# A change to a kernel

A Trainium2 kernel in Tile. Each change is traced through the code before it is run; then its result is given, and at the end why.

## The inputs

The reference program's inputs, by name, type and shape:

~~~text
x: float32 [8192, 32]
src: int32 [262144]
dst: int32 [262144]
edge_attr_32: float32 [262144, 32]
edge_attr_4: float32 [262144, 4]
edge_type_64: int32 [262144]
edge_weight: float32 [262144]
L0_gnn_weight: float32 [64, 32, 32]
L3_gnn_W1: float32 [32, 64]
L3_gnn_b1: float32 [64]
L3_gnn_W2: float32 [64, 256]
L3_gnn_b2: float32 [256]
L3_gnn_si_w0: float32 [8, 8]
L3_gnn_si_w1: float32 [8, 8]
~~~

## The kernel

This version passes the check below. Parts that the changes do not touch are left out, as marked.

~~~python
from contextlib import ExitStack
import numpy as np
import concourse.bacc as bacc
import concourse.bass as bass
import concourse.tile as tile
from concourse import mybir
from concourse._compat import with_exitstack
from concourse.bass_utils import run_bass_kernel_spmd
from concourse.masks import make_identity
FP = mybir.dt.float32
BF = mybir.dt.bfloat16
I32 = mybir.dt.int32
AF = mybir.ActivationFunctionType
OP = mybir.AluOpType
AX = mybir.AxisListType
PSUM = bass.MemoryType.PSUM
DRAM = bass.MemoryType.DRAM
P = 128
N = 8192
E = 262144
D = 32
R = 64
NB = N // P
# ... lines 24 to 27 left out
TT = E // P
GT = 8
GG = TT // GT
WS = N // GG
WT = 32
LC = 8
NC = E // P
TG = 4
# ... lines 36 to 44 left out
BC = 16
CH = 64
CC = 512
NCC = P * D // CC
def ready(c):
    return min(GG, 4 * (LC * (c + 1) - 1) + 5)
# ... lines 51 to 53 left out
def plan():
# ... lines 55 to 62 left out
    for g in range(GG):
# ... lines 64 to 66 left out
        while due >= 1:
            if job is None:
# ... lines 69 to 82 left out
    if job is not None:
        out[-1][4] = True
    return out
class Flow:
# ... lines 87 to 89 left out
    def after(self, *marks):
        for sem, n in filter(None, marks):
            if self.seen.get(id(sem), 0) < n:
                self.e.wait_ge(sem, n)
                self.seen[id(sem)] = n
        return self.e
    def mark(self, ins):
        ins.then_inc(self.sem, 1)
        self.n += 1
        self.seen_self = self.n
        return (self.sem, self.n)
# ... lines 101 to 107 left out
    def mark(self):
        return (self.sem, self.n)
MS = 64
# ... lines 111 to 116 left out
WIN = 48
# ... lines 118 to 121 left out
def in_order(ctx: ExitStack, tc, x, a, w0, w1, b1, w2, si, keep):
# ... lines 123 to 136 left out
    for name, dt in (("src", I32), ("row", I32), ("rel", FP)):
# ... lines 138 to 140 left out
    sb("iota_s", [P, P])
# ... lines 142 to 145 left out
    sb("small", [P, 8])
    sb("lnf", [P, 3, LC * D])
    sb("lns", [P, 4, LC])
    sb("arena", [P, AW])
    m["bank"] = pool.tile([P, 8, 512], FP, name="bank")
    res = keep.tile([P, NB, D], FP, name="x_a")
    m["x_a"] = res
# ... lines 153 to 156 left out
def raw_layers(tc, x, a, w0, w1, b1, w2, si, m, bad):
    nc = tc.nc
    PE, V, A, G, S = (Flow(tc, e, n) for e, n in ((nc.tensor, "pe"), (nc.vector, "dve"), (nc.scalar, "act"),
                                                  (nc.gpsimd, "pool"), (nc.sync, "sp")))
    bank, arena = m["bank"], m["arena"]
    x_a, x_b, src, row, rel = (m[k] for k in ("x_a", "x_b", "src", "row", "rel"))
    ident, shift, stack, small = (m[k] for k in ("ident", "shift", "stack", "small"))
    iota_s = m["iota_s"]
    ytab, xtab, hist, cmat = (m[k] for k in ("ytab", "xtab", "hist", "cmat"))
    amat = [m["amat0"], m["amat1"]]
    class Carve:
        def __init__(self, at=0):
            self.at = at
        def __call__(self, *shape, dt=FP, parts=P):
            n = int(np.prod(shape))
            words = n // {BF: 2, U8: 4}.get(dt, 1)
# ... lines 173 to 188 left out
    def own(f, ins):
        mk = f.mark(ins)
        f.after(mk)
        return mk
# ... lines 193 to 207 left out
    oh = cut(4, GT // 2, P, 2, dt=BF)
    xp = cut(4, GT, 3, D, dt=BF)
    win = cut(WIN, D)
# ... lines 211 to 216 left out
    nxt = cut(TT, dt=I32)
# ... lines 218 to 236 left out
    iota = bank[:, 7, 0:P]
# ... lines 238 to 240 left out
    dsti = rel.bitcast(I32)
# ... lines 242 to 246 left out
    nxt_in = load(A, "ld_nxt", nxt, a["nxt"])
# ... lines 248 to 252 left out
    g2 = G.mark(G.e.iota(base, pattern=[[WS, GG], [0, GT]], base=-WS, channel_multiplier=0))
    g0 = G.mark(G.e.iota(iota_s, pattern=[[1, P]], base=0, channel_multiplier=0,
# ... lines 255 to 263 left out
    own(G, G.e.affine_select(out=mask, in_=mask, compare_op=OP.is_ge, fill=0.0, base=0,
                             pattern=[[0, 16], [-8, 16]], channel_multiplier=1))
    g4 = G.mark(G.e.affine_select(out=mask, in_=mask, compare_op=OP.is_ge, fill=0.0, base=7,
                                  pattern=[[0, 16], [8, 16]], channel_multiplier=-1))
    nm = G.mark(G.e.iota(node, pattern=[[1, 64]], base=0, channel_multiplier=64,
                         allow_small_or_imprecise_dtypes=True))
    eps, ok = small[:, 0:1], small[:, 2:6]
    V.e.memset(eps, EPS)
    V.e.memset(small[:, 1:2], 1.0)
    V.after(g0)
    V.e.tensor_copy(m["iota_b"], iota_s[:, 0:16])
    pair = m["pair"]
    own(V, V.e.tensor_copy(pair, iota_s[:, :, None].to_broadcast([P, P, 2])))
    V.e.tensor_copy(iota, pair.rearrange("p c r -> p (c r)").bitcast(FP))
# ... lines 278 to 281 left out
    own(V, V.e.memset(small[:, 6:8], 0.0))
    begun = {}
    def beginnings():
        bf, xi = base.rearrange("p g t -> p (g t)"), x_a.rearrange("p d f -> p (d f)").bitcast(I32)
        V.after(dst_in, g2)
        own(V, V.e.tensor_tensor(bf, dsti, bf, op=OP.subtract))
        own(V, V.e.tensor_scalar(xi, bf, 15, None, op0=OP.bitwise_and))
        own(V, V.e.tensor_copy(lo_b.rearrange("p (n t g) -> p n t g", t=GT, g=16),
                               xi.rearrange("p (n g t) -> p n t g", t=GT, g=16)))
        own(V, V.e.tensor_scalar(xi, bf, 4, None, op0=OP.arith_shift_right))
# ... lines 292 to 294 left out
        own(V, V.e.tensor_tensor(nxt, dsti, nxt, op=OP.is_gt))
        V.e.tensor_reduce(ok[:, 2:3], nxt, AX.X, OP.max)
        own(V, V.e.tensor_copy(rel, bf))
# ... lines 298 to 313 left out
        for k in range(8):
# ... lines 315 to 323 left out
            cm = own(V, V.e.tensor_reduce(c16[:, 2 * k:2 * k + 2, :], ev, AX.X, OP.add))
            yield
        S.after(cm)
        hm = h_ld.add(S.e.dma_start(hist[2:GG + 2].rearrange("(s g) h c -> (g h) s c", s=16), c16))
        yield
        S.after(hm)
# ... lines 330 to 350 left out
        own(V, V.e.tensor_copy(small[:, 7:8], bank[:, 6, 0:1]))
        own(V, V.e.tensor_scalar(idx, pre[:, 1 - f, :], small[:, 7:8], None, op0=OP.add))
# ... lines 353 to 366 left out
        own(V, V.e.tensor_reduce(ok[:, 3:4], pre[:, f, :], AX.X, OP.max))
        V.e.tensor_reduce(ok[:, 0:1], rel, AX.X, OP.max)
        own(V, V.e.tensor_reduce(ok[:, 1:2], rel, AX.X, OP.min))
# ... lines 370 to 372 left out
        om = V.mark(V.e.tensor_scalar(ok[:, 3:4], ok[:, 3:4], float(MS), ok[:, 2:3], op0=OP.is_gt, op1=OP.max))
# ... lines 374 to 376 left out
        PE.after(om)
        pm = PE.mark(PE.e.matmul(bank[0:1, 6, 8:9], ok[:, 3:4], small[:, 1:2], start=True, stop=True))
# ... lines 379 to 389 left out
    for j in range(NB // 4):
        for c in range(4):
            if busy:
                busy = next(rest, 0) is None
            u = (4 * j + c) % NY
            ld = y_ld[u]
            for h in range(2):
# ... lines 397 to 406 left out
                freed[b] = Q.mark(Q.e.tensor_copy(o, yp) if Q is V else Q.e.activation(o, yp, AF.Copy))
# ... lines 408 to 410 left out
    x_in = load(S, "ld_x", x_a, x.rearrange("(d p) f -> p d f", p=P))
# ... lines 412 to 437 left out
    def normalize(l, c, acc, pm, x_in, x_out, x3=None, more=None):
        ds = slice(c * LC, (c + 1) * LC)
        y, yc, sq = (lnf[:, k].rearrange("p (d f) -> p d f", f=D) for k in range(3))
        V.after(pm, ln_last[0])
        read = own(V, V.e.tensor_add(y, acc.rearrange("p (d f) -> p d f", f=D), x_in[:, ds, :]))
        if more is not None:
            own(V, V.e.tensor_add(y, y, more[:, ds, :]))
        own(V, V.e.tensor_reduce(lns[:, 0], y, AX.X, OP.add))
        own(V, V.e.tensor_scalar(lns[:, 1], lns[:, 0], 1.0 / D, None, op0=OP.mult))
        vm = V.mark(V.e.tensor_sub(yc, y, lns[:, 1, :, None].to_broadcast([P, LC, D])))
        A.after(vm)
        V.after(A.mark(A.e.activation(sq, yc, AF.Square)))
        A.after(V.mark(V.e.tensor_reduce(lns[:, 2], sq, AX.X, OP.add)))
        V.after(A.mark(A.e.activation(lns[:, 0], lns[:, 2], AF.Sqrt, bias=eps, scale=1.0 / D)))
        own(V, V.e.reciprocal(lns[:, 3], lns[:, 0]))
        xo = x_out[:, ds, :]
        ln_last[0] = V.mark(V.e.tensor_tensor(xo, yc, lns[:, 3, :, None].to_broadcast([P, LC, D]), op=OP.mult))
        if x3 is not None:
            r1, r2 = y, sq
            V.after(ln_last[0])
            own(V, V.e.tensor_copy(x3[:, ds, 0:D], xo))
            own(V, V.e.tensor_sub(r1, xo, x3[:, ds, 0:D]))
            own(V, V.e.tensor_copy(x3[:, ds, D:2 * D], r1))
            own(V, V.e.tensor_sub(r2, r1, x3[:, ds, D:2 * D]))
            ln_last[0] = V.mark(V.e.tensor_copy(x3[:, ds, 2 * D:], r2))
        if l == 2:
            S.after(ln_last[0])
            x_st.add(S.e.dma_start(xtab.rearrange("(d p) f -> p d f", p=P)[:, ds, :], xo))
        return read
    def windows(c, acc, free):
        d0 = c * LC
        todo = []
        for j in [0, 1, 2, 3, -2, -1, 4]:
            lo, hi = 0, LC
# ... lines 472 to 477 left out
        nw = win.shape[1] // 4
        wv = win.rearrange("p (d j) f -> p d j f", j=4)
# ... lines 480 to 487 left out
        for n, (j, lo, hi, g0) in enumerate(pieces):
            ins = PE.e.matmul(acc[:, lo * D:hi * D].rearrange("p (d f) -> p d f", f=D),
# ... lines 490 to 497 left out
    def one_hot(o, t, n):
        return V.e.tensor_tensor(o, iota[:, None, :].to_broadcast([P, n, P]),
                                 rel[:, t:t + n, None].to_broadcast([P, n, P]), op=OP.is_equal)
# ... lines 501 to 507 left out
        V.e.tensor_scalar(holdi, srci, 7, None, op0=OP.arith_shift_right)
        own(V, V.e.tensor_tensor(key, key, node[:, :, None].to_broadcast([P, 64, MS]), op=OP.subtract))
        own(V, V.e.tensor_scalar(key, key, 0.0, 1000.0, op0=OP.not_equal, op1=OP.mult))
        own(V, V.e.tensor_scalar(srci, srci, 127, None, op0=OP.bitwise_and))
# ... lines 512 to 536 left out
    def matrices(i):
# ... lines 538 to 550 left out
        for q in range(4):
# ... lines 552 to 555 left out
            for j in range(4):
                for h in range(2):
                    hs_ = slice(64 * h, 64 * h + 64)
# ... lines 559 to 589 left out
    def load1(n, *more):
        c, z = items[n]
        k, before = slot_of(n)
        S.after(stored[8 * c + 6], stored[8 * c + 7], used1.get(before), *more)
        land1[n] = m_ld[k].add(S.e.dma_start(slot1[k], amat[c // 16][c % 16, z, 0:P * 2048].rearrange("(p w) -> p w", w=2048)))
    def pump():
        while loaded[0] < n_in + 5:
# ... lines 597 to 599 left out
            if made < 8 * (c + 1) or (before is not None and before >= 0 and before not in used1):
# ... lines 601 to 604 left out
    def products(n, acc, first, last):
# ... lines 606 to 609 left out
        for s in range(8):
            q = s % 4
            ins = PE.e.matmul(acc[q * D:(q + 1) * D, :].rearrange("p (u h j) -> p u h j", h=2, j=4),
                              x_b[:, 8 * z + s, :], mv[:, s], start=(first and s < 4), stop=(last and s >= 4),
# ... lines 614 to 616 left out
    def take(dest, acc, pm, *free):
        A.after(pm, *free)
        return A.mark(A.e.activation(dest.rearrange("p (u j h) -> p u h j", h=2, j=4),
                                     acc.rearrange("p (u h j) -> p u h j", h=2, j=4), AF.Copy))
# ... lines 621 to 643 left out
    def layer1(g):
        ended = []
        while order1 and order1[0][0] == g:
            _, c, z, first, last, h = order1.pop(0)
            n = n_in - len(order1) - 1
            PE.after(acc_free[0])
            pm = products(n, bank[:, 6, 256 * h:256 * (h + 1)], first, last)
            pump()
            if last:
# ... lines 653 to 668 left out
    def widen(c, ks=range(4)):
# ... lines 670 to 673 left out
        for k in ks:
            o = ring[k].rearrange("p (u r) -> p u r", r=64)
            ms = []
            for e, F in enumerate((V, A)):
                us = slice(SHARE[e], SHARE[e + 1])
                F.after(land[32 + c], ring_free[k])
                src_, dst_ = v[:, us, 64 * k:64 * (k + 1)], o[:, us, :]
                ms.append(F.mark(F.e.activation(dst_, src_, AF.Copy) if F is A else F.e.tensor_copy(dst_, src_)))
            cast[c].append(ms)
    def early_counts(g):
# ... lines 684 to 689 left out
        elif 4 <= k < 12:
            q, u = (k - 4) // 4, slice((k - 4) % 4 * 32, (k - 4) % 4 * 32 + 32)
# ... lines 692 to 698 left out
    NO = 4
    oh_free = [None] * NO
    agg_free = [freed[0], freed[0]]
    G.after(r0, *y_done)
    V.after(*y_done)
    own(V, V.e.tensor_copy(rel_b, rel))
# ... lines 705 to 707 left out
    done = 0
    per = 4
    AHEAD = 12
# ... lines 711 to 714 left out
    def fetch_rows(g, h, let):
        if g < GG:
            G.after(let)
            gathers(ytab, row, g * GT // WT, g * GT % WT + h * GT // 2, GT // 2)
            if h == 1:
                landed[g] = under_way[-1]
# ... lines 721 to 728 left out
        own(V, V.e.tensor_scalar(pi, xv.bitcast(I32), upper16, None, op0=OP.bitwise_and))
        V.e.tensor_copy(part[0], tf(x_ps))
        taken[k][g % 4] = own(V, V.e.tensor_tensor(r, xv, x_ps, op=OP.subtract))
        own(V, V.e.tensor_scalar(pi, r.bitcast(I32), upper16, None, op0=OP.bitwise_and))
# ... lines 733 to 735 left out
    def bank_out(n):
        V.after(sums_of[per * n + per - 1])
        agg_free[n % 2] = vm = V.mark(V.e.tensor_reduce(
            win[:, per * n % WIN:per * n % WIN + per, :], bank[:, n % 2, 0:per * 3 * D].rearrange("p (g c f) -> p g f c", c=3, f=D),
            AX.X, OP.add))
        return vm
    prev_parts = [None]
    for g in range(AHEAD):
        for h in range(2):
            fetch_rows(g, h, None)
    for g in range(GG + 2):
        if g >= 2 and (g - 2) % per == per - 1:
            vm = bank_out((g - 2) // per)
            while done < NB // LC and ready(done) <= g - 1:
                acc = bank[:, (g - 2) // per % 2, 0:LC * D]
                agg_free[(g - 2) // per % 2] = vm = normalize(0, done, acc, windows(done, acc, (vm,)), x_a, x_b)
                normed[done] = ln_last[0]
                done += 1
        if g >= GG:
            continue
        h, bk, c = g % NO, (g // per) % 2, g % per
# ... lines 757 to 759 left out
        pairs(oh[:, h], P, rel_b[:, g * GT:(g + 1) * GT])
        PE.after(parts(g))
        if c == 0:
            PE.after(agg_free[bk])
        for t in range(GT):
            ins = PE.e.matmul(bank[:, bk, 3 * c * D:3 * (c + 1) * D], oh[:, h, t // 2, :, t % 2],
# ... lines 766 to 768 left out
        fetch_rows(g + AHEAD, 0, sums_of[g])
# ... lines 770 to 775 left out
        fetch_rows(g + AHEAD, 1, now(PE))
        layer1(g)
        if made == CB and soon[0] is None:
            soon[0] = g
        if soon[0] is not None:
# ... lines 781 to 813 left out
    zf = [None, None]
    own_part = [None]
    zx_in = {}
    def self_part(j):
# ... lines 818 to 822 left out
        PE.after(normed2[j // 2], zf[u], own_part[0])
# ... lines 824 to 826 left out
    def self_rest(j):
        xv = x_b[:, 4 * j:4 * j + 4, :].rearrange("p d f -> p (d f)")
        u = j % 2
        PE.after(zx_in[j], zf[1 - u])
        V.after(PE.mark(PE.e.matmul(bank[:, 6, 0:P], zx[:, u], sis, start=True, stop=True)))
        zf[u] = V.mark(V.e.tensor_add(z[:, 4 * j:4 * j + 4, :].rearrange("p d f -> p (d f)"), bank[:, 6, 0:P], xv))
    def turn(l, c, n, am):
        nb = 2 if l == 1 else 4
        o = outs[0] % 2
        d0 = c * nb % LC
# ... lines 837 to 841 left out
        if d0 + nb == LC:
            out_free[o] = normalize(l, c * nb // LC, bank[:, 2 + o, 0:LC * D], pm, x_b if l == 1 else x_a,
                                    x_a if l == 1 else x_b, x3 if l == 1 else None,
                                    y1 if l == 1 else None)
            outs[0] += 1
            if l == 2:
                normed2[c * nb // LC] = ln_last[0]
# ... lines 849 to 859 left out
        if pend:
            turn(*pend)
        pend = (1, c, c, am)
        if c == 0:
            widen(0, [2])
    bring(1, pm)
    turn(*pend)
    ring_free[3] = pm
    widen(0, [3])
    PE.after(ln_last[0])
    lag = []
    self_todo, self_open = [], []
    for c in range(16):
        n = 32 + c
        b = n % 2
        if len(lag) > 1:
            c0 = lag[0][1]
            turn(*lag.pop(0))
            if c0 % 2 == 1:
                self_todo += [c0 - 1, c0]
        for j in self_open:
            self_rest(j)
        self_open = [j for j in self_todo if j < c - 3][:2]
        for j in self_open:
            self_todo.remove(j)
            self_part(j)
        PE.after(sum_bank[b])
        for k in range(4):
            PE.after(*cast[c][k])
            mv = ring[k].rearrange("p (u s j) -> p s u j", s=16, j=4)
            for s4 in range(4):
                for e in range(3):
                    for q in range(4):
                        s = 4 * s4 + q
                        ins = PE.e.matmul(bank[q * D:(q + 1) * D, b, 0:512].rearrange("p (u j) -> p u j", j=4),
                                          x3[:, 16 * k + s, e * D:(e + 1) * D], mv[:, s],
                                          start=(k == 0 and s4 == 0 and e == 0), stop=(k == 3 and s4 == 3 and e == 2),
                                          tile_position=(0, q * D))
            ring_free[k] = pm = PE.mark(ins)
        bring(c + 2)
        widen(c + 1)
        A.after(pm, sum_free[b])
        sum_bank[b] = am = A.mark(A.e.activation(
            sums[:, b, 0:512].rearrange("p (u j h) -> p u h j", h=2, j=4),
            bank[:, b, 0:512].rearrange("p (u h j) -> p u h j", h=2, j=4), AF.Copy))
        lag.append((2, c, n, am))
    for x in lag:
        turn(*x)
        if x[1] % 2 == 1:
            self_todo += [x[1] - 1, x[1]]
    free = [now(PE), now(V), now(A), now(G)]
    for j in self_open:
        self_rest(j)
    for j in self_todo:
        self_part(j)
        self_rest(j)
    cut = Carve()
    xg = cut(4, WT, D)
    win = cut(GG, D)
    taken[:] = [[None] * (WT // TP) for _ in range(4)]
    G.after(*free)
    w1_s = cut(64)
    b1_s = cut(1)
    w2_s = cut(256)
    b2_s = cut(256)
    hs = cut(2, 512)
    ef = cut(3, 2, 512)
    sh = cut(3, WT, 4)
    a0 = cut(2, WT, 16)
    vs = cut(8, 8, 3)
    a1 = cut(8, 8)
    vm = cut(2, WT, 3, 8)
    MW = 344
    NP, NO = 6, 6
    LAG3 = 4
    p = cut(NP, 4, MW)
    pr = cut(2, 4, 64)
    red = cut(2, 4, 8)
    oh = cut(NO, 4, P)
    r1 = cut(24)
# ... lines 940 to 946 stand in the diff
    for h in range(2):
        c_ld.add(S.e.dma_start(b1_s[64 * h:64 * h + 64], b1))
        c_ld.add(S.e.dma_start(w2_s[64 * h:64 * h + 64], w2[0:64, :]))
    c_in = c_ld.add(S.e.dma_start(b2_s, w2[64:65, :].to_broadcast([P, 256])))
    e_ld = [Landing(tc, f"ld_ef{k}") for k in range(3)]
    s_ld = [Landing(tc, f"ld_sh{k}") for k in range(3)]
    ef_free, sh_free = [None] * 3, [None] * 3
    NQ = TT // 4
    G.after(x_st.mark())
    batch = {}
    def fetch(s):
        k = s % 3
        S.after(ef_free[k], sh_free[k])
        e_in = e_ld[k].add(S.e.dma_start(ef[:, k], a["ea32"][:, 2 * s:2 * s + 2, :]))
        s_in = s_ld[k].add(S.e.dma_start(sh[:, k].rearrange("p t c -> p (t c)"),
                                         a["ea4"][:, 4 * s * WT:4 * (s + 1) * WT]))
        batch[s] = dict(e=e_in, s=s_in)
    AHEAD = 8
    rows = {}
    factor = {}
    def fetch_rows(q):
        if q < NQ:
            G.after(quad.get(q - AHEAD, {}).get("w"))
            rows[q // 2] = gathers(xtab, src, q // 8, q % 8 * 4, 4)
    def factors(r):
        k, landed = rows[r]
        s, ts = r // 4, slice(r % 4 * 8, r % 4 * 8 + 8)
        b = batch[s]
        b["xg"] = k
        u = s % 2
        if r % 4 == 0:
            shb = sh[:, s % 3]
            V.after(b["s"])
            V.after(V.mark(V.e.tensor_scalar(shb, shb, ALPHA, None, op0=OP.mult)))
        shv = sh[:, s % 3, ts]
        V.after(landed[-1], factor.get(r - 1))
        xv = xg[:, k, ts]
        v = xv[:, :, 8:].rearrange("p t (i m) -> p t i m", m=3)
        vmk = V.mark(V.e.tensor_tensor(vs, v, shv[:, :, None, 1:4].to_broadcast([P, 8, 8, 3]), op=OP.mult))
        V.e.tensor_tensor(a0[:, u, ts, 0:8], xv[:, :, 0:8], shv[:, :, 0:1].to_broadcast([P, 8, 8]), op=OP.mult)
        V.e.tensor_tensor(vm[:, u, ts].rearrange("p t m i -> p t i m"), v,
                          shv[:, :, None, 0:1].to_broadcast([P, 8, 8, 3]), op=OP.mult)
        V.after(vmk)
        rm = V.mark(V.e.tensor_reduce(a1, vs, AX.X, OP.add))
        V.after(rm)
        factor[r] = V.mark(V.e.tensor_scalar(a0[:, u, ts, 8:16], a1, float(C110), None, op0=OP.mult))
    fetch(0)
    fetch(1)
    fetch(2)
    PE.after(*free)
# ... lines 997 to 1026 stand in the diff
        return PE.e.matmul(bank[:, b, c0:512].rearrange("p (r c) -> p r c", c=256), ident,
                           b2_s[:, None, :].to_broadcast([P, 2 - c0 // 256, 256]), start=(c0 == 0), stop=True,
                           skip_group_check=True)
    def biases(k, wp):
        A.after(w_free[k])
        return A.mark(A.e.activation(wp, b2_s[:, None, :].to_broadcast([P, 4, 256]), AF.Copy))
    for q in range(AHEAD):
        fetch_rows(q)
# ... lines 1035 to 1066 stand in the diff
        V.after(prev)
        if q < NQ:
            V.after(factor[q // 2])
        V.after(quad.get(q - NP, {}).get("a"))
        ins = None
        if 0 <= q - 2 < NQ:
            c = q - 2
            ins = V.e.tensor_tensor(p[:, c % NP, :, 320:344].rearrange("p t (o m) -> p t o m", m=3),
                                    red[:, c % 2, :, :, None].to_broadcast([P, 4, 8, 3]),
                                    sh[:, (c // 8) % 3, (c % 8) * 4:(c % 8) * 4 + 4, None, 1:4].to_broadcast([P, 4, 8, 3]),
                                    op=OP.mult)
# ... lines 1078 to 1089 stand in the diff
                              xg[:, batch[s]["xg"], qs, None, 0:8].to_broadcast([P, 4, 8, 8]), op=OP.mult)
            V.e.tensor_tensor(pq[:, :, 0:128].rearrange("p t (o k) -> p t o k", k=16),
                              wp[:, :, 0:128].rearrange("p t (o k) -> p t o k", k=16),
                              a0[:, u, qs, None, :].to_broadcast([P, 4, 8, 16]), op=OP.mult)
            for mm in range(3):
                ins = V.e.tensor_tensor(pq[:, :, 128 + 64 * mm:192 + 64 * mm].rearrange("p t (o i) -> p t o i", i=8),
# ... lines 1096 to 1102 stand in the diff
                w_free[k] = d
                if 4 * (q + 1) % TP == 0:
                    taken[batch[s]["xg"]][4 * (q % 8) // TP] = d
            if 0 <= q - 2 < NQ and (q - 2) % 8 == 7:
                s = (q - 2) // 8
                sh_free[s % 3] = d
                if s + 3 < NS:
                    fetch(s + 3)
# ... lines 1111 to 1129 stand in the diff
    nc = tc.nc
    V, A, G, T = nc.vector, nc.scalar, nc.gpsimd, nc.tensor
    dram = ctx.enter_context(tc.tile_pool(name="dram", bufs=1, space=DRAM))
    const = ctx.enter_context(tc.tile_pool(name="const", bufs=1))
    recs = dram.tile([NSLOT, W], FP, name="recs")
    ytab = dram.tile([N * R, D], FP, name="ytab")
    xtabs = [dram.tile([N, D], FP, name=f"xtab{i}") for i in range(3)]
    parts = [dram.tile([NG, P, D], FP, name=f"parts{i}") for i in range(4)]
    ident = const.tile([P, P], FP, name="ident")
    make_identity(nc, ident)
    iota_n = const.tile([P, P], FP, name="iota_n")
    G.iota(iota_n, pattern=[[1, P]], base=0, channel_multiplier=0, allow_small_or_imprecise_dtypes=True)
    iota_p = const.tile([P, 1], FP, name="iota_p")
    G.iota(iota_p, pattern=[[0, 1]], base=0, channel_multiplier=1, allow_small_or_imprecise_dtypes=True)
    eps = const.tile([P, 1], FP, name="eps")
    V.memset(eps, EPS)
    ones_f = const.tile([P, P], FP, name="ones_f")
    V.memset(ones_f, 1.0)
    gsel = const.tile([P, 5, NB], FP, name="gsel")
    with ExitStack() as ph:
        big = ph.enter_context(tc.tile_pool(name="big", bufs=1))
        wk = ph.enter_context(tc.tile_pool(name="wk", bufs=2))
        rp = ph.enter_context(tc.tile_pool(name="rp", bufs=3))
        ps = ph.enter_context(tc.tile_pool(name="ps", bufs=1, space=PSUM))
        dst_i = big.tile([P, NC], I32, name="dst_i")
        nc.sync.dma_start(dst_i, dst.rearrange("(p c) -> p c", p=P))
        src_i = big.tile([P, NC], I32, name="src_i")
        A.dma_start(src_i, src.rearrange("(p c) -> p c", p=P))
        et_i = big.tile([P, NC], I32, name="et_i")
        A.dma_start(et_i, et.rearrange("(p c) -> p c", p=P))
        ew_s = big.tile([P, NC], FP, name="ew_s")
        nc.sync.dma_start(ew_s, ew.rearrange("(p c) -> p c", p=P))
        bk_i = big.tile([P, NC], I32, name="bk_i")
        V.tensor_scalar(bk_i, dst_i, 7, None, op0=OP.arith_shift_right)
        bk = big.tile([P, NC], BF, name="bk")
        V.tensor_copy(bk, bk_i)
        lo_i = big.tile([P, NC], I32, name="lo_i")
        V.tensor_scalar(lo_i, dst_i, 127, None, op0=OP.bitwise_and)
        cnt = big.tile([P, NB], FP, name="cnt")
        for b in range(NB):
            eq = wk.tile([P, NC], BF, name="eq")
            V.tensor_scalar(eq, bk, float(b), None, op0=OP.is_equal, op1=OP.add, accum_out=cnt[:, b:b + 1])
        upper = big.tile([P, P], FP, name="upper")
        V.tensor_scalar(upper, iota_n, iota_p, None, op0=OP.is_gt)
        upper_b = big.tile([P, P], BF, name="upper_b")
        V.tensor_copy(upper_b, upper)
        ones_b = big.tile([P, P], BF, name="ones_b")
        V.memset(ones_b, 1.0)
        def groups_of(shape, n, name):
            i = big.tile(shape, I32, name=name + "_i")
            V.tensor_scalar(i, n, float(GE - 1), None, op0=OP.add)
            j = big.tile(shape, I32, name=name + "_j")
            V.tensor_scalar(j, i, GE.bit_length() - 1, None, op0=OP.arith_shift_right)
            f = big.tile(shape, FP, name=name)
            V.tensor_copy(f, j)
            return f
        nb_ps = ps.tile([NB, P], FP, name="pa")
        T.matmul(nb_ps, cnt, ones_f, start=True, stop=True)
        pg = groups_of([NB, P], nb_ps, "pg")
        gs_ps = ps.tile([P, NB], FP, name="pa")
        T.matmul(gs_ps, pg, upper[:NB, :NB], start=True, stop=True)
        gstart = big.tile([P, NB], FP, name="gstart")
        V.tensor_copy(gstart, gs_ps)
        ge_ps = ps.tile([P, NB], FP, name="pa")
        T.matmul(ge_ps, pg, ident[:NB, :NB], start=True, stop=True)
        gend = big.tile([P, NB], FP, name="gend")
        V.tensor_add(gend, gstart, ge_ps)
        gid = big.tile([P, 5], FP, name="gid")
        G.iota(gid, pattern=[[P, 5]], base=0, channel_multiplier=1, allow_small_or_imprecise_dtypes=True)
        for c in range(5):
            lt = big.tile([P, NB], FP, name="lt")
            V.tensor_scalar(lt, gend, gid[:, c:c + 1], None, op0=OP.is_gt)
            V.scalar_tensor_tensor(gsel[:, c, :], gstart, gid[:, c:c + 1], lt, op0=OP.is_le, op1=OP.mult)
        nn_ps = ps.tile([P, 1], FP, name="pa")
        cnt2 = big.tile([P, NB, 2], FP, name="cnt2")
        V.tensor_copy(cnt2, cnt[:, :, None].to_broadcast([P, NB, 2]))
        T.matmul(nn_ps, cnt2.rearrange("p b h -> p (b h)"), ones_f[:, :1], start=True, stop=True)
        pn = big.tile([P, 2], FP, name="pn")
        V.tensor_copy(pn[:, 1:2], nn_ps)
        pgc = groups_of([P, 1], pn[:, 1:2], "pgc")
        V.tensor_copy(pn[:, 0:1], pgc)
        half = big.tile([P, NB, 2], FP, name="half")
        G.iota(half, pattern=[[2, NB], [0, 2]], base=0, channel_multiplier=0, allow_small_or_imprecise_dtypes=True)
        par_i = big.tile([P, 1], I32, name="par_i")
        G.iota(par_i, pattern=[[0, 1]], base=0, channel_multiplier=1)
        par_j = big.tile([P, 1], I32, name="par_j")
        V.tensor_scalar(par_j, par_i, 1, None, op0=OP.bitwise_and)
# ... lines 1217 to 1236 left out
        V.tensor_scalar(s_(4), s_(3), float(GE), s_(2), op0=OP.mult, op1=OP.add)
# ... lines 1238 to 1241 left out
        G.iota(jv, pattern=[[1, half_ge]], base=0, channel_multiplier=0, allow_small_or_imprecise_dtypes=True)
        V.tensor_scalar(s_(7), par, float(half_ge), None, op0=OP.mult)
        jw = big.tile([P, half_ge], FP, name="jw")
        V.tensor_scalar(jw, jv, s_(7), None, op0=OP.add)
        used = big.tile([P, half_ge], FP, name="used")
        V.tensor_scalar(used, jw, s_(1), s_(6), op0=OP.is_lt, op1=OP.mult)
        ppos = big.tile([P, half_ge], I32, name="ppos")
        V.scalar_tensor_tensor(ppos, jw, s_(5), used, op0=OP.add, op1=OP.add)
# ... lines 1250 to 1258 left out
        G.iota(iota_b, pattern=[[1, NB], [0, BC]], base=0, channel_multiplier=0, allow_small_or_imprecise_dtypes=True)
        before = big.tile([P, BC, BC], BF, name="before")
# ... lines 1261 to 1271 left out
            yp = ps.tile([P, R * D], FP, name="py")
# ... lines 1273 to 1278 left out
        V.tensor_scalar(run, gstart, float(GE), None, op0=OP.mult)
        ea32_v = ea32.rearrange("(p c) d -> p c d", p=P)
        ea4_v = ea4.rearrange("(p c) d -> p c d", p=P)
        for ch in range(NC // CH):
            cs = slice(ch * CH, (ch + 1) * CH)
# ... lines 1284 to 1303 left out
            V.tensor_reduce(pos, pw, AX.X, OP.add)
            sel = wk.tile([P, nk, BC], FP, name="sel")
            for k in range(nk):
                oh = wk.tile([P, NB, BC], BF, name="oh")
                V.tensor_tensor(oh, iota_b, bkc[:, k, None, :].to_broadcast([P, NB, BC]), op=OP.is_equal)
                s = wk.tile([P, NB], BF, name="s")
                with nc.allow_low_precision(reason="whole numbers up to 16"):
                    V.tensor_reduce(s, oh, AX.X, OP.add)
# ... lines 1312 to 1320 left out
                V.tensor_tensor(pr, oh, base[:, :, None].to_broadcast([P, NB, BC]), op=OP.mult)
                V.tensor_reduce(sel[:, k], pr.rearrange("p b c -> p c b"), AX.X, OP.add)
# ... lines 1323 to 1339 left out
    def layer(l, table, x_in, x_out):
        with ExitStack() as ph:
            sb = ph.enter_context(tc.tile_pool(name=f"sb{l}", bufs=2))
            pst = ph.enter_context(tc.tile_pool(name=f"ps{l}", bufs=1, space=PSUM))
            if l == 3:
                w1_s = sb.tile([P, TG, 64], FP, name="w1_s", bufs=1)
                V.memset(w1_s, 0.0)
                for t in range(TG):
                    nc.sync.dma_start(w1_s[t * D:(t + 1) * D, t, :], w1)
                b1_s = sb.tile([64, 1], FP, name="b1_s", bufs=1)
                nc.sync.dma_start(b1_s, b1)
                w2_s = sb.tile([65, 256], FP, name="w2_s", bufs=1)
                nc.sync.dma_start(w2_s, w2)
# ... lines 1353 to 1357 left out
            for g in range(NSG):
                ts = slice(g * ST, (g + 1) * ST)
                gs = slice(g * SG, (g + 1) * SG)
# ... lines 1361 to 1373 left out
                elif l == 3:
                    msg = edge_products(sb, pst, g, rc, xg, w1_s, b1_s, w2_s, hts)
# ... lines 1376 to 1378 left out
                for q in range(SG):
                    oh = sb.tile([P, TG, P], FP, name="oh", bufs=4)
                    t0 = g * ST + q * TG
                    V.tensor_tensor(oh, iota_n[:, None, :].to_broadcast([P, TG, P]),
                                    meta[:, t0:t0 + TG, 2:3].to_broadcast([P, TG, P]), op=OP.is_equal)
                    for t in range(TG):
                        T.matmul(agg[:, q, :], oh[:, t, :], msg[:, q * TG + t, :], start=(t == 0), stop=(t == TG - 1))
# ... lines 1386 to 1388 left out
        with ExitStack() as ph:
            sb = ph.enter_context(tc.tile_pool(name=f"ln{l}", bufs=2))
            pst = ph.enter_context(tc.tile_pool(name=f"lnps{l}", bufs=2, space=PSUM))
# ... lines 1392 to 1399 left out
            for c in range(NCC):
                cs = slice(c * CC, (c + 1) * CC)
# ... lines 1402 to 1405 left out
                acc = pst.tile([NB, CC], FP, name="acc")
                for a in range(5):
                    k = P if a < 4 else NG - 4 * P
                    T.matmul(acc, gsel[:k, a, :], pt[:k, a, :], start=(a == 0), stop=(a == 4))
                y = sb.tile([NB, nn, D], FP, name="y")
                yf = y.rearrange("b n d -> b (n d)")
                V.tensor_add(yf, acc, x_in[:, cs])
# ... lines 1413 to 1423 left out
                V.tensor_reduce(st[:, 0], y, AX.X, OP.add)
# ... lines 1425 to 1428 left out
                A.activation(sq, yc, AF.Square)
                V.tensor_reduce(st[:, 2], sq, AX.X, OP.add)
                sd = sb.tile([NB, nn], FP, name="sd")
                A.activation(sd, st[:, 2], AF.Sqrt, bias=eps[:NB], scale=1.0 / D)
# ... lines 1433 to 1437 left out
    def edge_products(sb, pst, g, rc, xg, w1_s, b1_s, w2_s, hts):
# ... lines 1439 to 1447 left out
        V.tensor_reduce(a0[:, :, 8:16], vs, AX.X, OP.add)
# ... lines 1449 to 1455 left out
        for q in range(SG):
            qs = slice(q * TG, (q + 1) * TG)
# ... lines 1458 to 1462 left out
            for t in range(TG):
                T.matmul(h_p[:, t, :], w1_s[:, t, :], ef, start=True, stop=True)
            h = hts[(g * SG + q) % len(hts)]
            A.activation(h[0:64], h_p, AF.Relu, bias=b1_s)
            w_p = pst.tile([P, TG, 256], FP, name="w_p", bufs=2)
            for t in range(TG):
                T.matmul(w_p[:, t, :], h[:, t, :], w2_s, start=True, stop=True)
# ... lines 1470 to 1472 left out
            V.tensor_reduce(msg[:, qs, 0:8], p0, AX.X, OP.add)
# ... lines 1474 to 1481 left out
            V.tensor_reduce(red[:, qs], p1.rearrange("p t k (o i) -> p t (k o) i", i=8), AX.X, OP.add)
# ... lines 1483 to 1502 left out
def kernel(**inputs):
# ... lines 1504 to 1520 left out
    laid["nxt"] = np.append(arrays["dst"][1:], arrays["dst"][-1:]).reshape(TT, P).T
# ... lines 1522 to 1532 left out
    more = {k[5:]: nc.dram_tensor(k, v.shape, mybir.dt.from_np(v.dtype), kind="ExternalInput").ap()
# ... lines 1534 to 1539 left out
~~~

## The check

Each version is built for the chip and then run in the instruction-level simulator with its race detector on. The run must end, and the outputs must be finite and agree with the reference within bounds. A version can fail by a data race, a semaphore race, a deadlock, NaN or inf, wrong values, a read of memory that it has not written, or a refusal by the build. The simulator fills memory that was never written with NaN and refuses most reads of bytes that still belong to an earlier tile. Tile gives a tile its slot at its first write; tiles of one tag take their slots in the order in which the code first writes them, while other ready work may be reordered; a deadlock over slots is found when the kernel is built.

## Change 1, to the kernel above

~~~diff
--- before.py
+++ after.py
@@ -940,7 +940,7 @@
     assert cut.at <= TOP
     S.after(*free)
     V.after(*free)
-    own(V, V.e.tensor_copy(iota, iota_s))
+    neg = own(V, V.e.tensor_scalar(rel, rel, -1.0, None, op0=OP.mult))
     c_ld = Landing(tc, "ld_c")
     for q in range(4):
         c_ld.add(S.e.dma_start(w1_s[q * D:(q + 1) * D, :], w1))
@@ -997,30 +997,30 @@
     A.after(*free)
     A.after(c_in)
     h_free = None
-    w_free = [zf[0], zf[1]]
-    agg_free = [None, None]
+    w_free = [None] * 3
+    agg_free = [None]
     quad = {}
     w_mark = {}
     nxt = [0]
     done = 0
     def w_bank():
-        k = nxt[0] % 2
+        k = nxt[0] % 3
         nxt[0] += 1
-        return k, bank[:, 3 + 2 * k:5 + 2 * k, :].rearrange("p b (h c) -> p (b h) c", c=256)
+        return k, bank[:, 2 * k:2 * k + 2, :].rearrange("p b (h c) -> p (b h) c", c=256)
     def hidden(q):
         s = q // 8
         k = s % 3
         PE.after(batch[s]["e"], quad.get(q - 1, {}).get("h", h_free))
         for h in range(2):
             r = q % 4 + h
-            ins = PE.e.matmul(bank[64 * h:64 * h + 64, 2, :], w1_s[r * D:(r + 1) * D, :],
+            ins = PE.e.matmul(bank[64 * h:64 * h + 64, 7, :], w1_s[r * D:(r + 1) * D, :],
                               ef[r * D:(r + 1) * D, k, (q % 8) // 4, :], start=True, stop=True,
                               tile_position=(r * D, 64 * h))
         pm = PE.mark(ins)
         if q % 8 == 6:
             ef_free[k] = pm
         A.after(pm, quad.get(q - 3, {}).get("w"))
-        hm = A.mark(A.e.activation(hs[:, q // 2 % 2], bank[:, 2, :], AF.Relu, bias=b1_s))
+        hm = A.mark(A.e.activation(hs[:, q // 2 % 2], bank[:, 7, :], AF.Relu, bias=b1_s))
         quad[q] = dict(h=hm)
         quad[q + 1] = dict(h=hm)
     def written(b, c0):
@@ -1035,32 +1035,45 @@
     factors(0)
     PE.after(c_in, *zf)
     hidden(0)
-    for b in range(3, 7):
+    for b in range(6):
         ins = written(b, 0)
-    w_free[:] = [PE.mark(ins)] * 2
-    for q in range(NQ + LAG3 + 2):
-        if q < NQ:
-            k, wp = w_bank()
-            bm = biases(k, wp)
+    w_free[:] = [PE.mark(ins)] * 3
+    def weights(q):
+        if q >= NQ:
+            return
+        k, wp = w_bank()
+        bm = biases(k, wp)
         if q % 2 == 0 and q + 2 < NQ:
             hidden(q + 2)
-        if q < NQ:
-            PE.after(quad[q]["h"], bm)
-            for t in (0, 2, 1, 3):
-                hp, c0 = slice(32 * (t & 2), 32 * (t & 2) + 64), 256 * (q % 2) + t % 2 * P
-                ins = PE.e.matmul(wp[:, t, :], hs[hp, q // 2 % 2, c0:c0 + P], w2_s[hp], start=False, stop=True,
-                                  skip_group_check=True)
-            quad[q]["w"] = PE.mark(ins)
-            quad[q]["k"] = k, wp
-            fetch_rows(q + AHEAD)
-        c = q - LAG3
-        if 0 <= c < NQ:
-            g = c // 2
-            PE.after(quad[c + 2]["v"], agg_free[g % 2] if c % 2 == 0 else None)
-            for t in range(4):
-                ins = PE.e.matmul(bank[:, g % 2, 0:MW], oh[:, c % NO, t, :], p[:, c % NP, t, :],
-                                  start=(c % 2 == 0 and t == 0), stop=(c % 2 == 1 and t == 3))
-            quad[c]["a"] = PE.mark(ins)
+        PE.after(quad[q]["h"], bm)
+        for t in (0, 2, 1, 3):
+            hp, c0 = slice(32 * (t & 2), 32 * (t & 2) + 64), 256 * (q % 2) + t % 2 * P
+            ins = PE.e.matmul(wp[:, t, :], hs[hp, q // 2 % 2, c0:c0 + P], w2_s[hp], start=False, stop=True,
+                              skip_group_check=True)
+        quad[q]["w"] = PE.mark(ins)
+        quad[q]["k"] = k, wp
+        fetch_rows(q + AHEAD)
+        A.after(neg, quad.get(q - NO, {}).get("a"))
+        o = oh[:, q % NO]
+        for t in range(4):
+            om = A.mark(A.e.activation(o[:, t], iota_s, AF.Square, bias=rel[:, 4 * q + t:4 * q + t + 1]))
+        A.after(om)
+        quad[q]["o"] = A.mark(A.e.activation(o, o, AF.Relu, bias=small[:, 1:2], scale=-1.0))
+    def take_up(q):
+        c = q - LAG3 - 1
+        if not (0 <= c < NQ and c % 2 == 1):
+            return
+        g = c // 2
+        V.after(quad[c]["a"])
+        V.e.tensor_reduce(win[:, g, 0:8], bank[:, 6, 0:128].rearrange("p (o k) -> p o k", k=16), AX.X, OP.add)
+        rm = V.mark(V.e.tensor_reduce(r1, bank[:, 6, 128:320].rearrange("p (mo i) -> p mo i", i=8), AX.X, OP.add))
+        V.after(rm)
+        agg_free[0] = V.mark(V.e.tensor_tensor(win[:, g, 8:].rearrange("p (o m) -> p o m", m=3),
+                                               bank[:, 6, 320:344].rearrange("p (o m) -> p o m", m=3),
+                                               r1.rearrange("p (m o) -> p o m", o=8), op=OP.add))
+    weights(0)
+    for q in range(NQ + LAG3 + 2):
+        weights(q + 1)
         prev = (V.sem, V.n)
         if q % 2 == 0 and q + 2 < NQ:
             factors(q // 2 + 1)
@@ -1078,12 +1091,22 @@
         if 0 <= q - 1 < NQ:
             ins = V.e.tensor_reduce(red[:, (q - 1) % 2], pr[:, (q - 1) % 2].rearrange("p t (o i) -> p t o i", i=8),
                                     AX.X, OP.add)
+        if q >= NQ and ins is not None:
+            last = V.mark(ins)
+        take_up(q)
+        c = q - LAG3
+        if 0 <= c < NQ:
+            g = c // 2
+            PE.after(quad[c]["o"], quad[c + 2]["v"], agg_free[0] if c % 2 == 0 else None)
+            for t in range(4):
+                pin = PE.e.matmul(bank[:, 6, 0:MW], oh[:, c % NO, t, :], p[:, c % NP, t, :],
+                                  start=(c % 2 == 0 and t == 0), stop=(c % 2 == 1 and t == 3))
+            quad[c]["a"] = PE.mark(pin)
         if q < NQ:
             k, wp = quad[q]["k"]
             s, u = q // 8, (q // 8) % 2
             qs = slice((q % 8) * 4, (q % 8) * 4 + 4)
             pq = p[:, q % NP]
-            one_hot(oh[:, q % NO], 4 * q, 4)
             V.after(quad[q]["w"])
             V.e.tensor_tensor(pr[:, q % 2].rearrange("p t (o i) -> p t o i", i=8),
                               wp[:, :, 128:192].rearrange("p t (o i) -> p t o i", i=8),
@@ -1096,7 +1119,7 @@
                                         wp[:, :, 192:256].rearrange("p t (o i) -> p t o i", i=8),
                                   vm[:, u, qs, mm, None, :].to_broadcast([P, 4, 8, 8]), op=OP.mult)
         if ins is not None:
-            d = V.mark(ins)
+            d = V.mark(ins) if q < NQ else last
             if q < NQ + 2:
                 quad.setdefault(q, {})["v"] = d
             if q < NQ:
@@ -1111,19 +1134,12 @@
         c = q - LAG3 - 1
         if 0 <= c < NQ and c % 2 == 1:
             g = c // 2
-            V.after(quad[c]["a"])
-            V.e.tensor_reduce(win[:, g, 0:8], bank[:, g % 2, 0:128].rearrange("p (o k) -> p o k", k=16), AX.X, OP.add)
-            rm = V.mark(V.e.tensor_reduce(r1, bank[:, g % 2, 128:320].rearrange("p (mo i) -> p mo i", i=8), AX.X, OP.add))
-            V.after(rm)
-            gm = V.mark(V.e.tensor_tensor(win[:, g, 8:].rearrange("p (o m) -> p o m", m=3),
-                                          bank[:, g % 2, 320:344].rearrange("p (o m) -> p o m", m=3),
-                                          r1.rearrange("p (m o) -> p o m", o=8), op=OP.add))
-            agg_free[g % 2] = gm
+            gm = agg_free[0]
             while done < NB // LC and ready(done) <= g + 1:
                 k, wp = w_bank()
-                acc = bank[:, 3 + 2 * k, 0:LC * D]
+                acc = bank[:, 2 * k, 0:LC * D]
                 windows(done, acc, (w_free[k], gm))
-                w_free[k] = normalize(3, done, acc, PE.mark(written(3 + 2 * k, 256)), z, x_a)
+                w_free[k] = normalize(3, done, acc, PE.mark(written(2 * k, 256)), z, x_a)
                 done += 1
 @with_exitstack
 def any_order(ctx: ExitStack, tc, x, src, dst, ea32, ea4, et, ew, w0, w1, b1, w2, si, out):
~~~

### Trace

1. The diff, hunk by hunk.
 - Hunk 1 drops the refresh of `iota` (bank 7) and negates `rel` in place on V; the mark is `neg`.
 - Hunk 2 makes three weight slots on banks 0-1, 2-3 and 4-5. `hidden` moves from bank 2 to bank 7, and `agg_free` gets one entry.
 - Hunk 3 preloads banks 0..5. `weights(q)` gathers biases, hidden, the weight matmuls, the gather and a one-hot made on A. `take_up(q)` holds the V reductions out of bank 6. `weights` runs one quad ahead.
 - Hunk 4 adds an early mark `last` when `q >= NQ`, calls `take_up(q)`, moves the aggregation matmuls (bank 6) to mid-iteration, and removes V's `one_hot`.
 - Hunk 5 reuses `last` as `d`.
 - Hunk 6 takes `gm` from `agg_free[0]` and puts the window accumulator in bank `2 * k`.

2. Does anything still need `iota` in bank 7, or the positive `rel`? The only reader of either in the loop was `one_hot(oh[:, q % NO], 4 * q, 4)`, which is gone. Earlier readers lie before `free = [now(PE), now(V), now(A), now(G)]`, which V waits for before negating and PE waits for before `hidden(0)`. A takes `neg` through `A.after(neg, ...)` before its first bias read. No reader is left behind.

3. Is the new one-hot equal to the old? A computes Square(`iota_s` + (-rel)), then Relu(1 - d²). For whole numbers d = 0 gives 1, |d| = 1 gives 0, and larger |d| is clamped to 0. The Trainium skill's ScalarE page gives func(scale * in + bias) with a `[128,1]` pointer bias, and puts square in the 1-ULP budget, so an error at d = 1 would be about 1e-7. `iota_s` was the source of the removed refresh, so it still holds 0..127. `small[:, 1:2]` was set by `V.e.memset(small[:, 1:2], 1.0)`; the later printed writes to `small` go to columns 2:6 and 6:8. `A.after(*free)` orders both reads. The in-place Relu follows `A.after(om)`, the mark of the fourth Square. Values are right.

4. Can A overwrite `oh` too early? Slot q % 6 was last read by agg(q-6), and `quad.get(q - NO, {}).get("a")` is awaited. weights(q) runs in iteration q-1 and agg(q-6) was issued in iteration q-2, so the key exists: weights(6) runs at q = 5, agg(0) at q = 4. In the other direction, PE waits for `quad[c]["o"]`. For the first six quads the bytes follow `A.after(*free)`. The later `self_rest` work uses `z` and `zx`, whose place is unseen; S loads `w1_s` from this same carve after `free` alone, and `assert cut.at <= TOP` bounds it.

5. Are the weight banks rotated safely? Quads 0, 1, 2, 3 take slots 0, 1, 2, 0. weights(3) runs at q = 2 and waits for `w_free[0]`, which iteration 0 set to d(0). A window in the tail of iteration q follows weights(q+1), so it takes the slot of q-1, whose mark exists. weights(q+2) then takes the slot of q, set in iteration q. A third slot request in one tail would hit the unread slot of q+1. `ready(c)` is 33, 65, ..., 225, then min(256, 257) = 256, so the thresholds are at least 31 apart and each tail does one window. The rotation holds.

6. Are the written-bits kept? `written(b, 0)` sets them for whole banks 0..5. After a window, `written(2 * k, 256)` sets columns 256:512 with no start, and the window matmuls cover 0:256. A's bias seeds are therefore accumulated onto, which fits the PSUM page: engine writes leave the bits alone.

7. Do leftovers in banks 0..7 collide with the first writes? Layer-2 readers of `bank[:, 2 + o]` and `bank[:, b]` precede `free`. Later `self_rest` reads of bank 6 are marked in `zf`, and `PE.after(c_in, *zf)` stands before `hidden(0)`. The copy out of `self_part` is partly left out, but PE waits for `zx_in[j]` in each `self_rest`. This closes.

8. Bank 6 is now single. Trip q = 6: `take_up` takes c = 1, waits for a(1) from iteration 5, reduces g = 0 and sets `agg_free[0]`. Then agg(2), even, waits for that mark before its start matmul. At q = 4, agg(0) finds None, bank 6 having been cleared by `zf`. At q = 7, agg(3) continues the group. Last: agg(511) at q = 515, take_up of 511 at q = 516, inside range(518). No overlap.

9. Does the early `take_up` break V's own order or the marks? `p[..., 320:344]` reads `red` from the previous iteration, and `V.after(prev)` covers it. For q < 512, d is still the mark on the last product, so v(q) covers p of q-2, and agg(c) waits for v(c+2). At q = 512 and 513 `ins` exists, so `last` is marked and becomes d; agg(511) finds `quad[513]["v"]`, set because 513 < 514. PE's result goes to `pin`, so `ins` is not overwritten. `r1` is rewritten two iterations later, behind `prev`.

10. Does the reorder make a cycle? Iteration q: PE weights(q+1) needs A's bias, which needs d(q-2), or d(q-1) after a window. A's one-hot needs a(q-5), issued in iteration q-1, which needs v(q-3). V's take_up needs a(q-5); its products need w(q) from iteration q-1. PE's agg(q-4) needs v(q-2) and the take_up mark, which V reaches with waits on older work only. The window tail: PE waits for d(q-1) and gm, V for PE, A for V; A's earlier queue entries wait only on older marks. Every edge points back.

11. `hidden(q+2)` inside weights(q): A waits for `quad[q-1]["w"]`, the last reader of that `hs` half. PE waits for `quad[q+1]["h"]`, the last read of bank 7. Batch s+3 is fetched in iteration 8s+9 and first used by `hidden` in iteration 8s+21. Gathers for quad q+9 reuse rows of quad q-23, whose `taken` mark is long set. `quad[q+2] = dict(...)` wipes no earlier field.

12. Weighing: no fault was met. The riskiest new access is the single bank 6 shared by agg and `take_up`, closed by `agg_free[0] if c % 2 == 0` with `take_up(q)` placed just before it. The leftover risk is in unseen lines (`self_part`, the carve bound). The forecast is that the version will pass.

Verdict before the run: it passes the check (chance of passing: 85 in 100).

### Result

The version passed the check.

## Why change 1 passed

A near version failed with a data race:

~~~text
PsumBankConflict: PSUM bank conflict (core 0): PE WRITE(bank_87) and the earlier DVE READ(bank_87) both use PSUM bank 6, partitions 0-31, and nothing orders them: the earlier instruction is DVE instruction #3282 and engine PE is only synchronized with DVE instructions through #3279.
Prior Instruction I-37889 : DVE TensorTensor out=[dt.float32@f_arena_86_set+30529:[[41200, 128], [1, 512]]] in=[dt.float32@bank_87_set+3416:[[4096, 128], [0, 4], [1, 128]], dt.float32@f_rel_75_set+12:[[2048, 128], [1, 4], [0, 128]]] op=AluOpType.is_equal 
[cut]
~~~

From that version to this one (the hunks that bear on the fault; 2 others are left out):

~~~diff
--- before.py
+++ after.py
@@ -941,6 +941,5 @@
     S.after(*free)
     V.after(*free)
-    iota = bank[:, 6, 344:344 + P]
-    own(V, V.e.tensor_copy(iota, iota_s))
+    neg = own(V, V.e.tensor_scalar(rel, rel, -1.0, None, op0=OP.mult))
     c_ld = Landing(tc, "ld_c")
     for q in range(4):
@@ -1055,4 +1054,10 @@
         quad[q]["k"] = k, wp
         fetch_rows(q + AHEAD)
+        A.after(neg, quad.get(q - NO, {}).get("a"))
+        o = oh[:, q % NO]
+        for t in range(4):
+            om = A.mark(A.e.activation(o[:, t], iota_s, AF.Square, bias=rel[:, 4 * q + t:4 * q + t + 1]))
+        A.after(om)
+        quad[q]["o"] = A.mark(A.e.activation(o, o, AF.Relu, bias=small[:, 1:2], scale=-1.0))
     def take_up(q):
         c = q - LAG3 - 1
@@ -1070,12 +1075,4 @@
     for q in range(NQ + LAG3 + 2):
         weights(q + 1)
-        c = q - LAG3
-        if 0 <= c < NQ:
-            g = c // 2
-            PE.after(quad[c + 2]["v"], agg_free[0] if c % 2 == 0 else None)
-            for t in range(4):
-                ins = PE.e.matmul(bank[:, 6, 0:MW], oh[:, c % NO, t, :], p[:, c % NP, t, :],
-                                  start=(c % 2 == 0 and t == 0), stop=(c % 2 == 1 and t == 3))
-            quad[c]["a"] = PE.mark(ins)
         prev = (V.sem, V.n)
         if q % 2 == 0 and q + 2 < NQ:
@@ -1095,4 +1092,15 @@
             ins = V.e.tensor_reduce(red[:, (q - 1) % 2], pr[:, (q - 1) % 2].rearrange("p t (o i) -> p t o i", i=8),
                                     AX.X, OP.add)
+        if q >= NQ and ins is not None:
+            last = V.mark(ins)
+        take_up(q)
+        c = q - LAG3
+        if 0 <= c < NQ:
+            g = c // 2
+            PE.after(quad[c]["o"], quad[c + 2]["v"], agg_free[0] if c % 2 == 0 else None)
+            for t in range(4):
+                pin = PE.e.matmul(bank[:, 6, 0:MW], oh[:, c % NO, t, :], p[:, c % NP, t, :],
+                                  start=(c % 2 == 0 and t == 0), stop=(c % 2 == 1 and t == 3))
+            quad[c]["a"] = PE.mark(pin)
         if q < NQ:
             k, wp = quad[q]["k"]
@@ -1100,6 +1108,4 @@
             qs = slice((q % 8) * 4, (q % 8) * 4 + 4)
             pq = p[:, q % NP]
-            one_hot(oh[:, q % NO], 4 * q, 4)
-            take_up(q)
             V.after(quad[q]["w"])
             V.e.tensor_tensor(pr[:, q % 2].rearrange("p t (o i) -> p t o i", i=8),
~~~

The easiest break is bank 6, now a single aggregation bank that PE writes and V reads. `take_up(q)` stands before the matmuls, and PE waits on `agg_free[0] if c % 2 == 0`. At q = 6 group 0 is therefore reduced before agg(2) starts group 1.

The near version kept `iota = bank[:, 6, 344:344 + P]`. The message's DVE read starts at bank offset 3416 = 6·512 + 344 and at rel offset 12 = 4·3, so it is `one_hot` of quad 3. The PE write is likely agg(0), at the top of iteration 4. It waited only for `quad[2]["v"]`, likely #3279, which leaves #3282 unordered.

Disjoint columns do not help. The message objects per bank and partitions, and the Trainium skill's PSUM page says that two engines on one bank and quadrant collide whatever the columns.

Here A builds `oh` from `iota_s` with Square and Relu, so no one-hot in this loop touches PSUM, and PE takes `quad[c]["o"]`. By the code, the near version also issued agg(2) before `take_up(6)`, with `agg_free[0]` still None. That is a further fault, not run, and the new order closes it.

On a chip. No chip run of this version is shown, and a pass in the simulator leaves that open.

The trace in hindsight. The forecast was right. Step 8 decided it, with step 2 showing that `one_hot`, the loop's reader of `iota`, is gone. The recount holds: agg(0) at q = 4, first `take_up` at q = 6, agg(511) at 515, its `take_up` at 516 within range(518), thresholds 33 to 225 and then 256.

Steps 4 and 7 leaned on left-out lines, namely the places of `z` and `zx` and the copy out of `self_part`. The pass settles those two doubts for the simulator only.

To carry over. When accumulators are packed into fewer PSUM banks, list every engine's access to each shared bank, constants parked in spare columns included, and check that each has a wait against the matmuls, since separate columns give no protection.
